# A change to a kernel

A Trainium2 kernel in raw Bass. Each change is traced through the code before it is run; then its result is given, and at the end why.

## The inputs

From the reference program:

~~~python
kernel_name = 'mk_gnn_ffn_d2_gnn_r8_f85f87'
~~~

The reference program's inputs, by name, type and shape:

~~~text
x: float32 [6250, 256]
src: int32 [200000]
dst: int32 [200000]
L0_gnn_W: float32 [256, 8, 32]
L0_gnn_att_src: float32 [8, 32]
L0_gnn_att_dst: float32 [8, 32]
L0_gnn_bias: float32 [256]
L0_ffn_gamma: float32 [256]
L0_ffn_beta: float32 [256]
L0_ffn_Wr: float32 [256, 8]
L0_ffn_br: float32 [8]
L0_ffn_W1: float32 [8, 256, 512]
L0_ffn_b1: float32 [8, 512]
L0_ffn_W2: float32 [8, 512, 256]
L0_ffn_b2: float32 [8, 256]
L1_gnn_W_f: float32 [128, 256]
L1_gnn_W_b: float32 [128, 256]
L1_gnn_bias_param: float32 [256]
L1_ffn_gate_w: float32 [256, 8]
L1_ffn_gate_b: float32 [8]
L1_ffn_w1: float32 [8, 256, 1024]
L1_ffn_b1: float32 [8, 1024]
L1_ffn_w2: float32 [8, 1024, 256]
L1_ffn_b2: float32 [8, 256]
~~~

## The kernel

This version passes the check below. Parts that the changes do not touch are left out, as marked.

~~~python
from contextlib import ExitStack
import concourse.bass as bass
from concourse import mybir
F32 = mybir.dt.float32
BF16 = mybir.dt.bfloat16
I32 = mybir.dt.int32
ALU = mybir.AluOpType
ACT = mybir.ActivationFunctionType
AX = mybir.AxisListType
P = 128
EPS = 1e-5
NEG_BIG = -1.0e38
CH = 16
# ... lines 14 to 20 left out
BLK = 256
# ... lines 22 to 26 left out
    def __init__(self, x, src, gat_W, w1, w2):
        self.N, self.D = x.shape
        self.E = src.shape[0]
        self.H = gat_W.shape[1]
        self.HD = gat_W.shape[2]
        self.NT = -(-self.N // P)
        self.TAIL = self.N - (self.NT - 1) * P
        self.NX1, self.F1 = w1.shape[0], w1.shape[2]
        self.NX2, self.F2 = w2.shape[0], w2.shape[2]
        self.CAP = -(-5 * self.N // (4 * self.NX2))
        self.CT = -(-self.CAP // P)
        self.HW = self.HD + 1
        self.W = self.H * self.HW + 1
        self.G1 = (2 * self.N + self.NX1 * (TOK1 - 1)) // TOK1
        self.G2 = self.NX2 * -(-self.CAP // TOK2)
        self.ROWS = self.NT * P
        self.BLOCKS = -(-self.E // BLK)
        self.BG = -(-(self.BLOCKS + 1) // P)
        self.PARTS = -(-self.E // P)
        self.PG = -(-self.PARTS // P)
        self.BATCH = -(-(self.BLOCKS + self.NT) // STEPS)
        self.SG = -(-(self.BATCH * STEPS + STEPS) // P)
        self.SUPER = 2 * -(-(self.PARTS + self.N) // (2 * P))
        assert self.ROWS > self.N and self.PG * P <= self.BG * P * (BLK // P)
        assert self.NT == GROUP * GROUP
        self.G1 += self.G1 % 2
        self.G2 += self.G2 % 2
        assert self.D == 2 * P and self.NT % GROUP == 0
class Core:
    def __init__(self, nc, ctx):
        self.nc, self.ctx = nc, ctx
        self.used = []
    def sem(self, name):
        self.used.append(self.nc.alloc_semaphore(name))
        return self.used[-1]
# ... lines 62 to 65 left out
    def sems(self, name, n):
        return [self.sem(f"{name}_{j}") for j in range(n)]
    def sb(self, ctx, name, shape, dt=F32):
        return ctx.enter_context(self.nc.sbuf_tensor(name, shape, dt))
    def ps(self, ctx, name, shape, dt=F32):
        return ctx.enter_context(self.nc.psum_tensor(name, shape, dt))
    def dram(self, name, shape, dt=F32):
        return self.nc.dram_tensor(name, shape, dt, kind="Internal").ap()
class Chain:
    def __init__(self, eng, sem, start=0):
        self.eng, self.sem, self.n = eng, sem, start
    def mark(self, ins):
        ins.then_inc(self.sem, 1)
        self.n = self.n + 1
    def link(self, ins):
        self.mark(ins)
        self.eng.wait_ge(self.sem, self.n)
# ... lines 83 to 85 left out
    def __init__(self, nc, engine, row, depth, lag, top):
        self.nc, self.engine, self.row, self.depth, self.lag, self.top = nc, engine, row, depth, lag, top
        self.at = {}
# ... lines 89 to 97 left out
def staged(eng, steps, stages, depth, tables=()):
    def tick(i, j):
        for s, stage in stages:
            back, slot = (0, j - s) if j >= s else (1, j - s + depth)
            if not isinstance(i, int):
                stage(i - back, slot, i * depth + (j - s), False)
            elif 0 <= i * depth + j - s < steps:
                stage(i - back, slot, i * depth + j - s, i == back)
    def fetch(i):
        for table in tables:
            table.fetch(i)
    rounds = steps // depth
    for i in range(2):
        fetch(i)
        for j in range(depth):
            tick(i, j)
    with eng.Fori(2, rounds) as i:
        fetch(i)
        for j in range(depth):
            tick(i, j)
    if any(lag for lag, _ in stages):
        fetch(rounds)
    for j in range(max(lag for lag, _ in stages)):
        tick(rounds, j)
# ... lines 122 to 125 left out
def setup(k, S, ins, C):
    nc = k.nc
    ld = k.sem("weights_loaded")
# ... lines 129 to 131 left out
    with ExitStack() as ctx:
# ... lines 133 to 138 left out
        pt = k.ps(ctx, "wfb_ps", [P, 4, P])
        block = ctx.enter_context(nc.Block())
        def row(v):
# ... lines 142 to 198 left out
def project_nodes(k, S, C, tag, x_res, rhs, n_out, out_sb, xn_all=None, load_x=None, affine=None, zeroed=(), xn_rows=None):
# ... lines 200 to 206 left out
    tp = k.sem(f"{tag}_rows_transposed")
# ... lines 208 to 213 left out
    with ExitStack() as ctx:
# ... lines 215 to 220 left out
        xn = k.sb(ctx, f"{tag}_xn", [P, GROUP, S.D])
        xT = k.sb(ctx, f"{tag}_xT", [P, GROUP, 2, P])
        pt = k.ps(ctx, f"{tag}_pt", [P, 2, 512])
# ... lines 224 to 228 left out
        def _(sp):
            if load_x is not None:
                sp.wait_ge(xl, 1)
                full, tail = rows_of(load_x, S)
                for g in range(S.NT // GROUP):
                    hi = min((g + 1) * GROUP, S.NT - 1)
# ... lines 235 to 330 left out
                def transpose(j):
                    pe.wait_ge(ln, g * ops + (head + (j + 1) * per_row))
                    if j >= 2:
                        pe.wait_ge(tc, g * GROUP + (j - 1))
                    for c in range(2):
                        last = pe.transpose(pt[:, j % 2, c * P:(c + 1) * P], xn[:, j, c * P:(c + 1) * P],
                                            C.ident[:, :])
                    last.then_inc(tp, 1)
# ... lines 339 to 354 left out
def store_gat_tables(k, S, C, pr, T):
# ... lines 356 to 358 left out
    with ExitStack() as ctx:
        rest = k.sb(ctx, "terms_rest", [P, S.NT, S.H])
        block = ctx.enter_context(nc.Block())
        @block.sync
        def _(sp):
            sp.wait_ge(ca, 3)
            for i in range(S.NT // GROUP):
                a, b = i * GROUP, (i + 1) * GROUP
                sp.dma_start(T.h[a * P:b * P, :].rearrange("(i p) d -> p i d", p=P), pr[:, a:b, 0:S.W]).then_inc(st, 16)
# ... lines 368 to 379 left out
def edge_lists(k, S, ins, T):
    nc = k.nc
    BG = S.BG
    full = S.E // (BLK * P)
    rest = S.BLOCKS - 1 - full * P
    tail = S.E - (S.BLOCKS - 1) * BLK
    assert full == BG - 1 and 0 < rest < P - 1 and 0 < tail < BLK
    pd = k.sem("edge_pads_written")
    ld = k.sem("edge_lists_loaded")
    ch = k.sem("edge_lists_chain")
    st = k.sem("edge_lists_stored")
    with ExitStack() as ctx:
# ... lines 392 to 400 left out
        hi = k.sb(ctx, "src_hi", [P, BG * BLK], BF16)
        lo = k.sb(ctx, "src_lo", [P, BG * BLK], BF16)
        block = ctx.enter_context(nc.Block())
        src, dst = ins["src"], ins["dst"]
        at = full * P * BLK
# ... lines 406 to 409 left out
        def _(pool):
            pool.memset(si[:, full, :], FAR_SRC).then_inc(pd, 1)
            pool.memset(di[:, full, :], FAR_DST).then_inc(pd, 1)
            pool.memset(di[0:1, 0, 0:1], -1).then_inc(pd, 1)
# ... lines 414 to 427 left out
        def _(sp):
            sp.wait_ge(pd, 3)
            for out, data in loads:
                sp.dma_start(out, data, allow_slow_non_contiguous=True).then_inc(ld, 16)
# ... lines 432 to 441 left out
            for n, out, data in stores:
                sp.wait_ge(ch, n)
                sp.dma_start(out, data).then_inc(st, 16)
            sp.wait_ge(st, 16 * len(stores))
        @block.vector
        def _(dve):
# ... lines 448 to 450 left out
            dve.wait_ge(pd, 3)
            dve.wait_ge(ld, 16 * len(loads))
# ... lines 453 to 461 left out
            c.mark(dve.scalar_tensor_tensor(out=flat(low), in0=flat(hi_i), scalar=-float(P), in1=flat(si),
                                            op0=ALU.mult, op1=ALU.add))
            c.mark(dve.scalar_tensor_tensor(out=val[:, :, :], in0=di[:, :, own], scalar=float(S.NT), in1=hi_i[:, :, :],
# ... lines 465 to 515 stand in the diff
    zr = k.sem("zeros_written")
    ch = k.sem("tables_chain")
    io = k.sem("tables_iota")
    rr = k.sem("step_rows_counted")
    bp = k.sem("step_rows_spread")
    bs = k.sem("step_blocks_ready")
# ... lines 522 to 528 left out
    bi = k.sem("unit_parts_ready")
    ub = k.sem("unit_first_spread")
    ws = k.sem("step_windows_stored")
    sg = k.sems("step_rows_gathered", SG)
    sd = k.sem("step_rows_local")
    sv = k.sem("step_rows_stored")
# ... lines 535 to 545 stand in the diff
        e0 = k.sb(ctx, "block_first_window", [1, NB], I32)
        e1 = k.sb(ctx, "block_last_window", [1, NB], I32)
        gf = k.sb(ctx, "window_first", [1, NB])
        gl_f = k.sb(ctx, "window_last", [1, NB])
        row = k.sb(ctx, "step_count_rows", [1, 2, NB])
# ... lines 551 to 558 left out
        sb = k.sb(ctx, "step_block", [P, SG])
# ... lines 560 to 568 left out
        pc = k.sb(ctx, "part_units_summed", [P, PG])
        pl = k.sb(ctx, "part_places", [P, PG], I32)
# ... lines 571 to 602 stand in the diff
            pieces = []
            if lo:
                pieces.append((out[0:1, lo:PG], bass.AP(tensor=dst.tensor, offset=first + lo * P, ap=[[PG * P, 1], [P, PG - lo], [1, 1]])[:, :, 0]))
                pieces.append((out[1:rows, :], bass.AP(tensor=dst.tensor, offset=first + PG * P, ap=[[PG * P, rows - 1], [P, PG], [1, 1]])[:, :, 0]))
# ... lines 607 to 616 left out
        def _(sp):
            ends = dst[0:(NB - 1) * BLK].rearrange("(a b e) -> a b e", a=1, e=BLK)
            last = dst[(NB - 1) * BLK:S.E].rearrange("(a e) -> a e", a=1)
            sp.dma_start(d0[:, 0:NB - 1], ends[:, :, 0], allow_slow_non_contiguous=True).then_inc(ld, 16)
            sp.dma_start(d1[:, 0:NB - 1], ends[:, :, BLK - 1], allow_slow_non_contiguous=True).then_inc(ld, 16)
            sp.dma_start(d0[:, NB - 1:NB], last[:, 0:1]).then_inc(ld, 16)
            sp.dma_start(d1[:, NB - 1:NB], last[:, S.E - (NB - 1) * BLK - 1:]).then_inc(ld, 16)
            sp.wait_ge(pd, 1)
            for out, data in part_loads:
# ... lines 626 to 632 stand in the diff
            sp.wait_ge(us, 16 * PG)
            sp.dma_start(us_r[:, :, :], T.steps[0:NQ * P, :].rearrange("(s p) c -> p s c", p=P),
                         allow_slow_non_contiguous=True).then_inc(ur, 16)
            for j in range(SG):
# ... lines 637 to 643 left out
                                 allow_slow_non_contiguous=True).then_inc(sv, 16)
                sp.wait_ge(xc, j + 1)
# ... lines 646 to 658 stand in the diff
            pool.memset(pe_i[:, 1, :], 1).then_inc(io, 1)
            pool.memset(pe_i[:, 2, :], 0).then_inc(io, 1)
            pool.wait_ge(io, 3)
            pool.memset(pe_i[0:1, 2, 0:1], -1).then_inc(pd, 1)
# ... lines 663 to 665 left out
            for j in range(PG):
                pool.indirect_dma_start(
                    out=T.steps[:, :], out_offset=bass.IndirectOffsetOnAxis(ap=pl[:, j:j + 1], axis=0),
                    in_=pv[:, j, :], in_offset=None).then_inc(us, 16)
            pool.wait_ge(bs, 1)
            for j in range(SG):
# ... lines 672 to 684 stand in the diff
            dve.memset(zero[:, :], 0.0).then_inc(zr, 1)
            c.mark(dve.memset(zrow[:, :], 0.0))
            c.mark(dve.memset(row[:, :, :], 0.0))
# ... lines 688 to 692 left out
            dve.wait_ge(pd, 1)
# ... lines 694 to 699 left out
            dve.nop(nofuse=True).then_inc(ut, 1)
            dve.wait_ge(ld, 64)
# ... lines 702 to 711 left out
            dve.nop(nofuse=True).then_inc(rr, 1)
# ... lines 713 to 715 left out
            dve.nop(nofuse=True).then_inc(ui, 1)
# ... lines 717 to 726 left out
            c.link(dve.tensor_tensor(sw[:, :], kn[:, 0:SG], ss[:, :], ALU.subtract))
            c.link(dve.tensor_scalar(sw[:, :], sw[:, :], float(S.NT - 1), None, ALU.min))
# ... lines 729 to 742 stand in the diff
                                              pg[:, A_COL:A_COL + 2 * NQ].rearrange("p (s c) -> p c s", c=2)[:, a, :], 0.0,
# ... lines 744 to 761 stand in the diff
            c.link(dve.tensor_scalar(w_i[:, :], w_i[:, :], P.bit_length() - 1, None, ALU.arith_shift_right))
            c.mark(dve.tensor_copy(C.swin[:, :], w_i[0:1, :]))
# ... lines 764 to 767 left out
        def _(pe):
# ... lines 769 to 775 left out
            for j in range(SG):
                pe.wait_ge(sg[j], 16)
                if j >= 1:
                    pe.wait_ge(xc, j)
# ... lines 780 to 813 stand in the diff
    NB = S.BATCH
    RING = 4
    FEATS = W - 1
# ... lines 817 to 824 left out
    li = k.sems("gat_sources_loaded", RING)
    lg = k.sems("gat_flags_loaded", RING)
    lt = k.sems("gat_targets_loaded", 2)
    ga = k.sems("gat_rows_gathered", RING)
# ... lines 829 to 833 left out
    vr = k.sem("gat_dst_terms_read")
# ... lines 835 to 838 left out
    cs = k.sem("gat_tile_carries_ready")
# ... lines 840 to 850 left out
    with ExitStack() as ctx:
# ... lines 852 to 885 left out
        def until(eng, sem, value):
            if not isinstance(value, int) or value > 0:
                eng.wait_ge(sem, value)
# ... lines 889 to 902 left out
        def _(sp):
            sp.dma_start(tab[:, :], T.window.rearrange("(b k) -> b k", b=1)).then_inc(wt, 16)
            def turn(n):
                sp.wait_ge(ot, n + 1)
                sp.nop(nofuse=True)
                until(sp, oc, n)
                sp.nop(nofuse=True)
                sp.dma_start_transpose(ob[:, :, :], oT[:, :, :].rearrange("p t e -> p (t e)")).then_inc(tr, 16)
            def slot(n, i, a):
# ... lines 912 to 918 left out
                sp.dma_start(idx[:, b, :], T.idx[bass.ds(n, 1), :, :].rearrange("a p t -> p (a t)")).then_inc(li[b], 16)
# ... lines 920 to 925 left out
                sp.dma_start(lst[:, b, :, :], T.least[:, bass.ds(n * TILES, TILES)].partition_broadcast(H)).then_inc(lg[b], 16)
# ... lines 927 to 933 left out
        def _(pool):
            pool.iota(sel_i[:, :], pattern=[[H, TILES]], base=0, channel_multiplier=-1).then_inc(io, 1)
            def slot(n, i, a):
# ... lines 937 to 942 left out
                for t in range(TILES):
                    pool.indirect_dma_start(
                        out=g[:, b, t, :], out_offset=None, in_=T.h[:, :],
                        in_offset=bass.IndirectOffsetOnAxis(ap=idx[:, b, t:t + 1], axis=0)).then_inc(ga[b], 16)
            rounds(pool, slot, 0)
        @block.scalar
        def _(act):
# ... lines 950 to 970 left out
            def onehots(n, a):
                b = a % RING
                if a >= RING:
                    act.wait_ge(sc, n * STEPS - STEPS * (RING - 1))
                act.wait_ge(tr, n * 16 + 16)
                nc.scalar.copy(o[:, b, :, :], ob[:, :, :]).then_inc(oc, 1)
# ... lines 977 to 1117 left out
        def _(pe):
# ... lines 1119 to 1122 left out
            def factors(j, a):
# ... lines 1124 to 1127 left out
                first = o[0:1, a % RING, 0, :]
# ... lines 1129 to 1197 left out
def gat_finish(k, S, C, acc, x_res, x_dram):
    nc = k.nc
    NT, H, HD, HW, D = S.NT, S.H, S.HD, S.HW, S.D
    NG = NT // GROUP
# ... lines 1202 to 1211 left out
        last = NG - 1
# ... lines 1213 to 1251 left out
        for at in range(0, flat.shape[1], ZCOLS):
# ... lines 1253 to 1256 left out
def gnn_split(k, S, C, T, z, x_res, zb3):
    nc = k.nc
    NG, W = S.NT // GROUP, S.D
# ... lines 1260 to 1300 left out
            def rest(out, data, n, g):
                dve.wait_ge(pc, 3 * g + n)
                dve.tensor_tensor(out[:, :, 0:P], data[:, :, 0:P], zf3[:, g % 2, :, n - 1, :], ALU.subtract)
                return dve.tensor_tensor(out[:, :, P:2 * P], data[:, :, P:2 * P], zb3[:, at(g), n - 1, :], ALU.subtract)
# ... lines 1305 to 1334 left out
def gnn_dense(k, S, C, T, z, x_res, zb3, acc):
    nc = k.nc
    NT, NQ, NC = S.NT, S.SUPER, CHUNKS
# ... lines 1338 to 1342 left out
    HITS = 2
    PAIRS = CHUNK * DUO // HITS
# ... lines 1345 to 1361 left out
    with ExitStack() as ctx:
# ... lines 1363 to 1375 left out
        py = k.ps(ctx, "back_ps", [P, 512])
# ... lines 1377 to 1396 left out
            def load(q):
                if q >= SLOTS:
                    sp.wait_ge(oh, NC // DUO * (q - SLOTS + 1))
                sp.dma_start(ct[:, q % SLOTS, :, :].rearrange("p a u -> p (a u)"), T.codes[q, :, :])\
                  .then_inc(cl[q % SLOTS], 16)
            def turn(q):
                sp.wait_ge(ae, NC * (q + 1))
                if q:
                    sp.wait_ge(te, 16 * q)
                if q >= SLOTS:
                    sp.wait_ge(yf, PARTS * ((q - SLOTS) // 2 + 1))
                sp.dma_start_transpose(AV[:, q % SLOTS, :].rearrange("p (h n) -> p h n", h=NT),
                                       AT[:, q % 2, :, :].rearrange("p h v -> p (h v)")).then_inc(te, 16)
# ... lines 1410 to 1416 left out
        def _(pool):
            pool.iota(i2_i[:, :], pattern=[[1, 2 * P]], base=0, channel_multiplier=0).then_inc(io, 1)
            for s in range(NQ):
# ... lines 1420 to 1422 left out
                pool.indirect_dma_start(
                    out=zfv[:, s % SLOTS, :], out_offset=None, in_=T.zf3[:, :],
                    in_offset=bass.IndirectOffsetOnAxis(ap=C.vnode[:, s:s + 1], axis=0)).then_inc(zg[r % 2], 16)
        @block.vector
        def _(dve):
# ... lines 1428 to 1433 left out
            def onehots(q, r, k, c):
                n = c // DUO % SLOTS
                if c == 0:
                    dve.wait_ge(cl[k % SLOTS], r * 16 + 16)
                until(dve, bu, q * NC + (c + DUO - DUO * SLOTS))
                at = slice(CHUNK * c, CHUNK * (c + DUO))
                for out, w, a in ((ol, P, 1), (oj, NT, 0)):
                    shape = [P, PAIRS, w, HITS]
                    last = dve.tensor_tensor(out[:, n, :, :, :],
                                             ct[:, k % SLOTS, a, at].rearrange("p (u t) -> p u t", t=HITS).unsqueeze(2)
                                             .to_broadcast(shape),
                                             io_b[:, 0:w, :].unsqueeze(1).to_broadcast(shape), ALU.is_equal)
                last.then_inc(oh, 1)
# ... lines 1447 to 1466 left out
            def sums(q, k, c):
                if c == 1 and 2 <= k <= NQ + 1:
                    add_back(q, k)
                if c % 2 and c <= 2 * HALF - 1 and 3 <= k <= NQ + 2:
                    add_front(q, k, c)
                if c == 2 * HALF and 1 <= k <= NQ:
                    sum_back(q, k)
# ... lines 1474 to 1496 left out
        def _(pe):
# ... lines 1498 to 1525 left out
            def front(q, r, k, c):
# ... lines 1527 to 1529 left out
                chunk, first = front_at(k, c)
# ... lines 1531 to 1549 left out
def gnn_finish(k, S, C, T, z, acc, x_res):
    nc = k.nc
    NT = S.NT
    PER = 4
    parts = [(a, min(a + PER, NT)) for a in range(0, NT, PER)]
    xl = k.sems("residual_loaded", NT // GROUP)
    tp = k.sem("front_turned")
# ... lines 1557 to 1559 left out
    with ExitStack() as ctx:
        yfT = z[:, :, :].rearrange("p n d -> p (n d)")[:, NT * P:2 * NT * P]
        y = k.sb(ctx, "front_scaled_sb", [P, 2, PER, P])
        pt = k.ps(ctx, "front_turn_ps", [P, 2, PER, P])
# ... lines 1564 to 1579 left out
        def _(dve):
            for n, (a, b) in enumerate(parts):
                shape = [P, b - a, P]
# ... lines 1583 to 1602 left out
def route(k, S, C, tag, tok, logits, bias, choices, n_exp, capacity, src_of, dst_of, weight, gtab):
    nc = k.nc
    NT, X = S.NT, n_exp
    groups = S.G1 if capacity is None else S.G2
# ... lines 1607 to 1615 left out
    RING = 4
    with ExitStack() as ctx:
# ... lines 1618 to 1636 left out
        gc = k.sb(ctx, f"{tag}_gcmp", [P, groups, X])
        gw = k.sb(ctx, f"{tag}_gw", [P, groups])
        sl_i = k.sb(ctx, f"{tag}_slot_int", [P, NT], I32)
        hi = k.sb(ctx, f"{tag}_slot_tile", [P, choices, NT])
        lo = k.sb(ctx, f"{tag}_slot_lane", [P, choices, NT])
# ... lines 1642 to 1649 left out
        pt = k.ps(ctx, f"{tag}_total_ps", [P, 512])
# ... lines 1651 to 1657 left out
        def _(dve):
# ... lines 1659 to 1670 left out
            if choices == 2:
# ... lines 1672 to 1678 left out
                dve.nop(nofuse=True).then_inc(ex, 1)
# ... lines 1680 to 1684 left out
            else:
                c.link(tt(pv[:, :, :], lg[:, :, :], wide(mx[:, 0, :]), ALU.subtract))
                dve.nop(nofuse=True).then_inc(ex, 1)
# ... lines 1688 to 1696 left out
            dve.nop(nofuse=True).then_inc(mr, 1)
# ... lines 1698 to 1747 left out
            dve.wait_ge(ou, choices * NT)
# ... lines 1749 to 1766 left out
        def _(pe):
# ... lines 1768 to 1770 left out
            pe.matmul(pt[:, 0:NT * X], C.ones[:, :], flat, start=True, stop=True).then_inc(rk, 1)
            for m in range(choices * NT):
# ... lines 1773 to 1779 stand in the diff
    D = S.D
    wl = k.sems(f"{tag}_weights_loaded", 2)
    xl = k.sems(f"{tag}_rows_loaded", 2)
    tp = k.sem(f"{tag}_rows_turned")
# ... lines 1784 to 1788 left out
    ys = k.sems(f"{tag}_out_stored", 2)
    with ExitStack() as ctx:
# ... lines 1791 to 1795 left out
        xT = k.sb(ctx, f"{tag}_rows_T", [P, 2, 2, tok])
        hT = k.sb(ctx, f"{tag}_hidden", [P, FC, tok])
        yo = k.sb(ctx, f"{tag}_out_rows", [P, 2, Q, D])
# ... lines 1799 to 1804 stand in the diff
            def load(i, b, t, first):
                e = expert_of(sp, t)
                if not first:
                    sp.wait_ge(yc, (t - 1) * Q)
                    sp.nop(nofuse=True)
                sp.dma_start(w1s[:, b, :, :], w1[bass.ds(e, 1), :, :].rearrange("a (c p) f -> p (a c) f", p=P)).then_inc(wl[b], 16)
# ... lines 1811 to 1817 stand in the diff
                if t >= 2:
                    pool.wait_ge(tp, 2 * (t - 1))
                for q in range(Q):
                    pool.indirect_dma_start(
                        out=xr[:, t % 2, q, :], out_offset=None, in_=xn[:, :],
                        in_offset=bass.IndirectOffsetOnAxis(ap=src_of[:, t * Q + q:t * Q + q + 1], axis=0)).then_inc(xl[t % 2], 16)
            def put(t):
                pool.wait_ge(yc, (t + 1) * Q)
                for q in range(Q):
                    pool.indirect_dma_start(
                        out=y[:, :], out_offset=bass.IndirectOffsetOnAxis(ap=dst_of[:, t * Q + q:t * Q + q + 1], axis=0),
                        in_=yo[:, t % 2, q, :], in_offset=None).then_inc(ys[t % 2], 16)
# ... lines 1830 to 1835 stand in the diff
                pool.wait_ge(ys[b], 16 * Q * (groups // 2))
        @block.tensor
        def _(pe):
            def turn(i, b, t, first):
                pe.wait_ge(xl[b], i * (16 * Q) + 16 * Q)
                if not (first and b == 0):
                    pe.wait_ge(tc, t * 2)
                for c in range(2):
                    for q in range(Q):
                        last = pe.transpose(px[:, c, q * P:(q + 1) * P], xr[:, b, q, c * P:(c + 1) * P], C.ident[:, :])
                    last.then_inc(tp, 1)
            def hidden(i, b, t, first):
# ... lines 1848 to 1856 left out
            def outs(i, b, t, first):
                pe.wait_ge(hc, t * FC + FC)
                for q in range(Q):
                    if not (first and b == 0 and q < 2):
                        pe.wait_ge(yc, t * Q + (q - 1))
                    for f in range(FC):
# ... lines 1863 to 1869 stand in the diff
                for f in range(FC):
                    act.wait_ge(hp, t * FC + (f + 1))
# ... lines 1872 to 1878 stand in the diff
                for c in range(2):
                    dve.wait_ge(tp, t * 2 + (c + 1))
                    if not first:
                        dve.wait_ge(hp, (t - 1) * FC)
                    dve.tensor_copy(xT[:, b, c, :], px[:, c, 0:tok]).then_inc(tc, 1)
            def outs(i, b, t, first):
                if not first:
                    dve.wait_ge(ys[b], i * (16 * Q))
# ... lines 1887 to 1893 stand in the diff
    parts = NT // GROUP
    gt = k.sems(f"{tag}_rows_taken", parts)
# ... lines 1896 to 1899 left out
    with ExitStack() as ctx:
# ... lines 1901 to 1906 left out
        def load(eng):
            for g in range(parts):
                for n in range(choices):
                    own = rows[n * S.ROWS:(n + 1) * S.ROWS, :].rearrange("(i p) d -> p i d", p=P)
                    at = slice(g * GROUP, (g + 1) * GROUP)
                    eng.dma_start(y[:, n, at, :], own[:, at, :]).then_inc(gt[g], 16)
        @block.vector
        def _(dve):
            c = Chain(dve, ch)
            shape = [P, GROUP, D]
            if guard:
                c.link(dve.memset(lim[:, :], 0.0))
            for g in range(parts):
                at = slice(g * GROUP, (g + 1) * GROUP)
                for n in range(choices):
                    dve.wait_ge(wd, g * choices + n + 1)
# ... lines 1923 to 1929 left out
                    ins = dve.tensor_tensor(x_res[:, at, :], x_res[:, at, :], v, ALU.add)
                    if n == choices - 1:
                        ins.then_inc(dn, 1)
# ... lines 1933 to 1935 left out
        def _(act):
            for g in range(parts):
                act.wait_ge(gt[g], 16 * choices)
# ... lines 1939 to 1966 left out
def gnn_moe_kernel(nc, ins, out):
    S = Shapes(ins["x"], ins["src"], ins["L0_gnn_W"], ins["L0_ffn_W1"], ins["L1_ffn_w1"])
    NT, D, H = S.NT, S.D, S.H
    with ExitStack() as top:
        k = Core(nc, top)
        C, T = Namespace(), Namespace()
        C.ident = k.sb(top, "ident", [P, P])
        C.ones = k.sb(top, "ones", [P, P])
        C.iota = k.sb(top, "iota", [P, P])
        C.upper = k.sb(top, "upper", [P, P])
        C.lower = k.sb(top, "lower", [P, P])
        C.wiota = k.sb(top, "wiota", [P, NT])
        C.eps = k.sb(top, "eps", [P, 1])
        C.one = k.sb(top, "one", [P, 1])
        C.waug = k.sb(top, "w_aug", [P, 2, D + 2 * H])
        C.wfb = k.sb(top, "w_fb", [P, 2, D])
        C.wr = k.sb(top, "w_router", [P, 2, S.NX1])
        C.wg = k.sb(top, "w_gate", [P, 2, S.NX2])
        C.br = k.sb(top, "b_router", [P, S.NX1])
        C.bg = k.sb(top, "b_gate", [P, S.NX2])
        C.gat_bias = k.sb(top, "gat_bias", [P, D])
        C.gnn_bias = k.sb(top, "gnn_bias", [P, D])
        C.gamma = k.sb(top, "gamma", [P, D])
        C.beta = k.sb(top, "beta", [P, D])
        C.in_deg = k.sb(top, "in_deg", [P, NT])
        C.out_deg = k.sb(top, "out_deg", [P, NT])
# ... lines 1993 to 1998 stand in the diff
        T.zf3 = k.dram("zf_piece_rows", [NT * P, 3 * P], BF16)
        T.gnn = k.dram("gnn_part_rows", [S.BG * P * SUB, 2 * P])
        T.gat = k.dram("gat_block_rows", [S.BG * P, 4 * BLK])
        T.idx = k.dram("gat_batch_sources", [S.SG * P // STEPS, P, TILES], I32)
        T.local = k.dram("gat_step_targets", [S.SG * P, BLK], BF16)
        T.flags = k.dram("gat_tile_flags", [S.SG * P * SUB, 2 * P])
        T.least = k.dram("gat_tile_least", [2, S.SG * P * SUB])
        T.window = k.dram("gat_step_windows", [S.SG * P], I32)
        T.hi = k.dram("source_his", [P, S.BG * BLK], BF16)
        T.lo = k.dram("source_los", [P, S.BG * BLK], BF16)
        T.steps = k.dram("unit_steps", [(S.SUPER + 1) * P, 2])
        T.codes = k.dram("unit_codes", [S.SUPER, P, 2 * P], BF16)
        T.xn = k.dram("normal_rows", [S.ROWS, D])
        T.y1 = k.dram("moe1_rows_out", [2 * S.ROWS + S.G1 * TOK1, D])
        T.y2 = k.dram("moe2_rows_out", [S.ROWS + S.G2 * TOK2, D])
# ... lines 2014 to 2020 left out
        with ExitStack() as gat:
            C.adst = k.sb(gat, "a_dst_pieces", [P, NT, 3 * H], BF16)
            with ExitStack() as ctx:
                x0 = k.sb(ctx, "x_in", [P, NT, D])
                pr = k.sb(ctx, "gat_products", [P, NT, D + 2 * H])
                project_nodes(k, S, C, "gat", x0, C.waug, D + 2 * H, pr, load_x=ins["x"], zeroed=[T.y1[0:2 * S.ROWS, :], T.y2[0:S.ROWS, :]])
                store_gat_tables(k, S, C, pr, T)
# ... lines 2028 to 2034 stand in the diff
                weight = k.sb(ctx, f"{tag}_weight", [P, choices, NT])
                gtab = k.sb(ctx, f"{tag}_group_expert", [1, groups], I32)
                with ExitStack() as inner:
                    xn = k.sb(inner, f"{tag}_xn_all", [P, NT, D])
                    logits = k.sb(inner, f"{tag}_raw_logits", [P, NT, X])
                    project_nodes(k, S, C, tag, x_res, rhs, X, logits, xn_all=xn, affine=affine, xn_rows=T.xn)
                    route(k, S, C, tag, tok, logits, bias, choices, X, capacity, src_of, dst_of, weight, gtab)
                per = groups // X
                if capacity is None:
                    def expert_of(eng, t):
                        return eng.value_load(gtab[0:1, bass.ds(t, 1)], min_val=0, max_val=X - 1)
                else:
# ... lines 2047 to 2056 stand in the diff
            project_nodes(k, S, C, "gnn", x_res, C.wfb, D, z)
            gnn_split(k, S, C, T, z, x_res, zb3)
            acc = k.sb(ctx, "back_acc", [P, NT + 1, P])
            gnn_dense(k, S, C, T, z, x_res, zb3, acc)
# ... lines 2061 to 2067 stand in the diff
        "L1_ffn_b2"]
def kernel(**inputs):
    import numpy as np
# ... lines 2071 to 2073 left out
    arrays, ins = {}, {}
    for name in _INS:
        a = np.ascontiguousarray(inputs[name])
        arrays["in_" + name] = a
        ins[name] = nc.dram_tensor("in_" + name, a.shape, mybir.dt.from_np(a.dtype), kind="ExternalInput").ap()
    shape = inputs["x"].shape
# ... lines 2080 to 2083 left out
~~~

## The check

Each version is built for the chip and then run in the instruction-level simulator with its race detector on. The run must end, and the outputs must be finite and agree with the reference within bounds. A version can fail by a data race, a semaphore race, a deadlock, NaN or inf, wrong values, a read of memory that it has not written, or a refusal by the build. The simulator fills memory that was never written with NaN and refuses most reads of bytes that still belong to an earlier tile. The race detector takes semaphore waits and drains, with what follows from them, as order. Queue order serves between TensorE's matmuls and transposes, except in the row-tile case below; on another engine it does not order a compute instruction's write after an earlier compute instruction's read, whatever the distance. It also counts as data races, when nothing orders them, two engines on one PSUM bank and 32-partition quadrant, reads included; two matmuls from different row tiles of one tiling mode into one bank and quadrant; and two Pool instructions in which different Q7 cores both read or both write the same 16 partitions, the cores being counted from each operand's start partition. A wait on an engine's compute instruction covers its earlier compute instructions. Most reads of SBUF or PSUM bytes last written under another tensor's name are refused, padding included.

## Change 1, to the kernel above

~~~diff
--- before.py
+++ after.py
@@ -465,51 +465,119 @@
                                             op0=ALU.mult, op1=ALU.add))
             dve.tensor_scalar(flat(fs), flat(fs), NEG_BIG, None, ALU.mult)
             c.mark(dve.tensor_scalar(flat(fe), flat(fe), NEG_BIG, None, ALU.mult))
-class SourceCount:
-    def __init__(self, k, S, C, T, ctx, out):
-        self.S, self.C, self.T, self.out = S, C, T, out
+class DenseTables:
+    def __init__(self, k, S, C, T, ctx):
+        self.nc, self.S, self.C, self.T = k.nc, S, C, T
         self.steps = S.BG * BLK // CH
+        self.extra = 3
+        assert self.steps == 2 * S.G1 and S.SUPER == S.G1 + 2 * self.extra
         self.ld = k.sem("count_lists_loaded")
         self.tb = k.sem("count_table_ready")
         self.co = k.sem("count_onehots_ready")
         self.cu = k.sem("count_onehots_used")
+        self.rg = k.sems("part_rows_gathered", 2)
+        self.cr = k.sem("codes_local")
+        self.tp = k.sem("codes_turned")
+        self.tc = k.sem("codes_copied")
+        self.cs = k.sems("codes_stored", 2)
         self.hi = k.sb(ctx, "count_hi", [P, S.BG * BLK], BF16)
         self.lo = k.sb(ctx, "count_lo", [P, S.BG * BLK], BF16)
         self.io = k.sb(ctx, "count_iota", [P, P, 2], BF16)
         self.ohl = k.sb(ctx, "count_onehot_lo", [P, 2, CH // 2, P, 2], BF16)
         self.ohh = k.sb(ctx, "count_onehot_hi", [P, 2, CH // 2, S.NT, 2], BF16)
-    def load(self, eng):
-        eng.dma_start(self.hi[:, :], self.T.hi[:, :]).then_inc(self.ld, 16)
-        eng.dma_start(self.lo[:, :], self.T.lo[:, :]).then_inc(self.ld, 16)
+        self.vr = k.sb(ctx, "part_rows", [P, 2, 2, P])
+        self.row = k.sb(ctx, "codes_out", [P, 2, 2 * P], BF16)
+        self.pd = k.ps(ctx, "source_counts_ps", [P, 512])
+        self.pt = k.ps(ctx, "codes_ps", [P, 512])
+    def codes_of(self, i, b, t):
+        if isinstance(t, int):
+            return [(n, n % 2, n // 2) for n in (range(3 * t, 3 * t + 3) if t < self.extra else [t + 2 * self.extra])]
+        return [(t + 2 * self.extra, b, i + self.extra)]
+    def load(self, sp):
+        sp.dma_start(self.hi[:, :], self.T.hi[:, :]).then_inc(self.ld, 16)
+        sp.dma_start(self.lo[:, :], self.T.lo[:, :]).then_inc(self.ld, 16)
+    def store(self, sp):
+        def stage(i, b, t, first):
+            for n, m, r in self.codes_of(i, b, t):
+                sp.wait_ge(self.tc, n + 1)
+                sp.nop(nofuse=True)
+                sp.dma_start(self.T.codes[bass.ds(n, 1), :, :].rearrange("a p c -> p (a c)"), self.row[:, m, :])\
+                  .then_inc(self.cs[m], 16)
+        return stage
+    def stored(self, sp):
+        for m in range(2):
+            sp.wait_ge(self.cs[m], 16 * (self.S.SUPER // 2))
+    def gather(self, pool, t):
+        for n, m, r in self.codes_of(0, 0, t):
+            if n >= 2:
+                pool.wait_ge(self.tp, n - 1)
+            pool.indirect_dma_start(
+                out=self.vr[:, m, :, :].rearrange("p a e -> p (a e)"), out_offset=None, in_=self.T.gnn[:, :],
+                in_offset=bass.IndirectOffsetOnAxis(ap=self.C.vpart[:, n:n + 1], axis=0)).then_inc(self.rg[m], 16)
     def table(self, dve):
         dve.tensor_copy(self.io[:, :, :], self.C.iota[:, :].unsqueeze(2).to_broadcast([P, P, 2])).then_inc(self.tb, 1)
         dve.wait_ge(self.tb, 1)
         dve.wait_ge(self.ld, 32)
-    def onehots(self, dve, t):
-        if t >= 2:
-            dve.wait_ge(self.cu, t - 1)
-        at = slice(t * CH, (t + 1) * CH)
+    def onehots(self, dve, n, j):
+        if not isinstance(n, int) or n >= 2:
+            dve.wait_ge(self.cu, n - 1)
         for out, data, w in ((self.ohl, self.lo, P), (self.ohh, self.hi, self.S.NT)):
             shape = [P, CH // 2, w, 2]
-            last = dve.tensor_tensor(out[:, t % 2, :, :, :],
-                                     data[:, at].rearrange("p (u t) -> p u t", t=2).unsqueeze(2).to_broadcast(shape),
+            last = dve.tensor_tensor(out[:, j, :, :, :],
+                                     data[:, bass.ds(n * CH, CH)].rearrange("p (u t) -> p u t", t=2).unsqueeze(2).to_broadcast(shape),
                                      self.io[:, 0:w, :].unsqueeze(1).to_broadcast(shape), ALU.is_equal)
         last.then_inc(self.co, 1)
-    def sums(self, pe, pd, t):
-        pe.wait_ge(self.co, t + 1)
-        for j in range(CH):
-            last = pe.matmul(pd, self.ohl[:, t % 2, j // 2, :, j % 2], self.ohh[:, t % 2, j // 2, :, j % 2],
-                             start=t == 0 and j == 0, stop=t == self.steps - 1 and j == CH - 1)
+    def compare(self, dve):
+        def stage(i, b, t, first):
+            if not isinstance(t, int) or t >= 1:
+                for j in range(2):
+                    self.onehots(dve, t * 2 + (j - 2), j)
+            for n, m, r in self.codes_of(i, b, t):
+                dve.wait_ge(self.rg[m], r * 16 + 16)
+                dve.tensor_scalar(self.vr[:, m, 0, :], self.vr[:, m, 0, :], self.C.vcode[:, bass.ds(n, 1)], None,
+                                  ALU.subtract).then_inc(self.cr, 1)
+        return stage
+    def sums(self, pe, n, j):
+        pe.wait_ge(self.co, n + 1)
+        for c in range(CH):
+            last = pe.matmul(self.pd[:, 0:self.S.NT], self.ohl[:, j, c // 2, :, c % 2], self.ohh[:, j, c // 2, :, c % 2],
+                             start=isinstance(n, int) and n == 0 and c == 0,
+                             stop=isinstance(n, int) and n == self.steps - 1 and c == CH - 1)
         last.then_inc(self.cu, 1)
-    def keep(self, dve, pd):
+    def turn(self, pe):
+        def stage(i, b, t, first):
+            if not isinstance(t, int) or t >= 1:
+                for j in range(2):
+                    self.sums(pe, t * 2 + (j - 2), j)
+            for n, m, r in self.codes_of(i, b, t):
+                pe.wait_ge(self.cr, n + 1)
+                if not isinstance(n, int) or n >= 1:
+                    pe.wait_ge(self.tc, n)
+                for a in range(2):
+                    last = pe.transpose(self.pt[:, a * P:(a + 1) * P], self.vr[:, m, a, :], self.C.ident[:, :])
+                last.then_inc(self.tp, 1)
+        return stage
+    def copy(self, act):
+        def stage(i, b, t, first):
+            for n, m, r in self.codes_of(i, b, t):
+                act.wait_ge(self.tp, n + 1)
+                if not isinstance(n, int) or n >= 2:
+                    act.wait_ge(self.cs[m], r * 16)
+                self.nc.scalar.copy(self.row[:, m, :], self.pt[:, 0:2 * P]).then_inc(self.tc, 1)
+        return stage
+    def rest(self, dve, pe):
+        for eng, step in ((dve, self.onehots), (pe, self.sums)):
+            if eng is not None:
+                for j in range(2):
+                    step(eng, self.steps - 2 + j, j)
+    def keep(self, dve):
         dve.wait_ge(self.cu, self.steps)
-        return dve.tensor_scalar(self.out[:, :], pd, 1.0, None, ALU.add)
+        dve.tensor_scalar(self.C.in_deg[:, :], self.pd[:, 0:self.S.NT], 1.0, None, ALU.add)
 def edge_tables(k, S, C, ins, T):
     nc = k.nc
     NB, NQ, SG = S.BLOCKS, S.SUPER, S.SG
     PB, PG, W = S.PARTS, S.PG, S.NT
     GS = P // STEPS
-    RING = 16
     ld = k.sem("block_ends_loaded")
     ul = k.sem("part_ends_loaded")
     pd = k.sem("part_pads_written")
@@ -535,11 +603,6 @@
     xp = k.sem("step_sources_turned")
     xc = k.sem("step_sources_copied")
     xs = k.sem("step_sources_stored")
-    rg = k.sems("part_rows_gathered", RING)
-    cr = k.sem("codes_local")
-    tp = k.sem("codes_turned")
-    tc = k.sem("codes_copied")
-    cs = k.sem("codes_stored")
     with ExitStack() as ctx:
         d0 = k.sb(ctx, "block_first", [1, NB], I32)
         d1 = k.sb(ctx, "block_last", [1, NB], I32)
@@ -571,32 +634,21 @@
         us_r = k.sb(ctx, "unit_steps_rows", [P, NQ, 2])
         uf = k.sb(ctx, "unit_column_sums", [P, 2, NQ + 1])
         ug = k.sb(ctx, "unit_sums", [P, 2, NQ])
-        bk_i = k.sb(ctx, "unit_part_int", [P, NQ], I32)
-        gc = k.sb(ctx, "unit_node_code", [P, NQ])
         w_i = k.sb(ctx, "super_window_int", [P, NQ], I32)
         w_f = k.sb(ctx, "super_window_f", [P, NQ])
         sr = k.sb(ctx, "step_rows", [P, SG, 4, SUB, P])
         sl = k.sb(ctx, "step_local", [P, SG, BLK], BF16)
         lm = k.sb(ctx, "step_least", [P, SG, 2, SUB])
         sx = k.sb(ctx, "step_sources", [P, SG, P, SUB], I32)
-        vr = k.sb(ctx, "part_rows", [P, RING, 2, P])
-        co = k.sb(ctx, "codes_out", [P, NQ, 2 * P], BF16)
-        count = SourceCount(k, S, C, T, ctx, C.in_deg)
         pw = k.ps(ctx, "step_rows_ps", [P, 4, 512])
         pg = k.ps(ctx, "unit_sums_ps", [P, 512])
         px = k.ps(ctx, "step_sources_ps", [P, SUB, P])
-        pt = k.ps(ctx, "codes_ps", [P, 2, 512])
         block = ctx.enter_context(nc.Block())
         dst = ins["dst"]
         half = -(-NB // 2)
         cuts = [(a, min(a + half, NB)) for a in (0, half)]
         A_OFF, A_SUM, A_COL, A_WIN = 0, 8, 8 + 2 * NQ, 8 + 4 * NQ
         assert A_WIN + NQ <= 512
-        early = 2 * SG
-        late = count.steps - early
-        def counted(m):
-            return range(2 * m, 2 * m + 2) if m < SG else \
-                range(early + (m - SG) * late // NQ, early + (m - SG + 1) * late // NQ)
         def ends_of(first, n, out):
             rows, rest = n // PG, n % PG
             lo = -(-max(-first, 0) // P)
@@ -626,7 +678,6 @@
                 sp.dma_start(out, data, allow_slow_non_contiguous=True).then_inc(ul, 16)
             sp.wait_ge(zr, 1)
             sp.dma_start(T.steps.rearrange("(p f) c -> p (f c)", p=P), zero[:, :]).then_inc(zd, 16)
-            count.load(sp)
             sp.wait_ge(bs, 1)
             sp.dma_start(T.window.rearrange("(j p) -> p j", p=P), sw_i[:, :],
                          allow_slow_non_contiguous=True).then_inc(ws, 16)
@@ -646,13 +697,9 @@
                 for m in range(GS):
                     sp.dma_start(T.idx[j * GS + m, :, :],
                                  sx[:, j, m * STEPS:(m + 1) * STEPS, :].rearrange("p k t -> p (k t)")).then_inc(xs, 16)
-            for s in range(NQ):
-                sp.wait_ge(tc, s + 1)
-                sp.dma_start(T.codes[s, :, :], co[:, s, :]).then_inc(cs, 16)
             sp.wait_ge(ws, 16)
             sp.wait_ge(sv, 16 * 5 * SG)
             sp.wait_ge(xs, 16 * GS * SG)
-            sp.wait_ge(cs, 16 * NQ)
         @block.gpsimd
         def _(pool):
             pool.memset(pe_i[:, 0, :], -5).then_inc(io, 1)
@@ -672,13 +719,6 @@
                 pool.indirect_dma_start(
                     out=sr[:, j, :, :, :].rearrange("p a t e -> p (a t e)"), out_offset=None, in_=T.gat[:, :],
                     in_offset=bass.IndirectOffsetOnAxis(ap=sb_i[:, j:j + 1], axis=0)).then_inc(sg[j], 16)
-            pool.wait_ge(bi, 1)
-            for s in range(NQ):
-                if s >= RING:
-                    pool.wait_ge(tp, s - RING + 1)
-                pool.indirect_dma_start(
-                    out=vr[:, s % RING, :, :].rearrange("p a e -> p (a e)"), out_offset=None, in_=T.gnn[:, :],
-                    in_offset=bass.IndirectOffsetOnAxis(ap=bk_i[:, s:s + 1], axis=0)).then_inc(rg[s % RING], 16)
         @block.vector
         def _(dve):
             c = Chain(dve, ch)
@@ -729,14 +769,11 @@
             c.mark(dve.tensor_copy(sw_i[:, :], sw[:, :]))
             c.link(dve.tensor_scalar(s0[:, :], sw[:, :], float(P), None, ALU.mult))
             dve.nop(nofuse=True).then_inc(bs, 1)
-            count.table(dve)
             for j in range(SG):
                 dve.wait_ge(sg[j], 16)
                 c.mark(dve.tensor_reduce(lm[:, j, :, :], sr[:, j, 2:4, :, :], AX.X, ALU.min))
                 dve.tensor_scalar(sl[:, j, :], sr[:, j, 1, :, :].rearrange("p t e -> p (t e)"), s0[:, j:j + 1], None,
                                   ALU.subtract).then_inc(sd, 1)
-                for t in counted(j):
-                    count.onehots(dve, t)
             dve.wait_ge(uc, 1)
             for a in range(2):
                 c.link(dve.tensor_tensor_scan(uf[:, a, 1:NQ + 1], zero[:, 0:NQ],
@@ -744,18 +781,11 @@
                                               ALU.add, ALU.add))
             c.link(dve.tensor_tensor(ug[:, :, :], pg[:, A_SUM:A_SUM + 2 * NQ].rearrange("p (s c) -> p c s", c=2),
                                      uf[:, :, 0:NQ], ALU.add))
-            c.link(dve.tensor_scalar(bk_i[:, :], ug[:, 0, :], 1.0, None, ALU.subtract))
+            c.mark(dve.tensor_scalar(C.vpart[:, :], ug[:, 0, :], 1.0, None, ALU.subtract))
             c.link(dve.tensor_tensor(ug[:, 1, :], kn[:, :], ug[:, 1, :], ALU.subtract))
             c.link(dve.tensor_scalar(ug[:, 1, :], ug[:, 1, :], float(S.ROWS - 1), None, ALU.min))
-            c.link(dve.tensor_scalar(gc[:, :], ug[:, 1, :], float(W), None, ALU.mult))
+            c.link(dve.tensor_scalar(C.vcode[:, :], ug[:, 1, :], float(W), None, ALU.mult))
             dve.nop(nofuse=True).then_inc(bi, 1)
-            for s in range(NQ):
-                dve.wait_ge(rg[s % RING], 16 * (s // RING + 1))
-                dve.tensor_scalar(vr[:, s % RING, 0, :], vr[:, s % RING, 0, :], gc[:, s:s + 1], None,
-                                  ALU.subtract).then_inc(cr, 1)
-                for t in counted(SG + s):
-                    count.onehots(dve, t)
-            c.mark(count.keep(dve, pw[:, 0, 0:S.NT]))
             dve.wait_ge(ub, 1)
             c.mark(dve.tensor_copy(C.vnode[:, :], ug[:, 1, :]))
             c.link(dve.tensor_copy(w_i[:, :], pg[:, A_WIN:A_WIN + NQ]))
@@ -780,34 +810,19 @@
                 for t in range(SUB):
                     last = pe.transpose(px[:, t, :], sr[:, j, 0, t, :], C.ident[:, :])
                 last.then_inc(xp, 1)
-                if j == 0:
-                    pe.wait_ge(bs, 1)
-                for t in counted(j):
-                    count.sums(pe, pw[:, 0, 0:S.NT], t)
             pe.wait_ge(ur, 16)
             steps = us_r[:, :, :].rearrange("p s c -> p (s c)")
             pe.wait_ge(ui, 1)
             pe.matmul(pg[:, A_SUM:A_SUM + 2 * NQ], C.upper[:, :], steps, start=True, stop=False)
             pe.matmul(pg[:, A_SUM:A_SUM + 2 * NQ], C.ident[:, :], steps, start=False, stop=True)
             pe.matmul(pg[:, A_COL:A_COL + 2 * NQ], C.ones[:, :], steps, start=True, stop=True).then_inc(uc, 1)
-            for s in range(NQ):
-                pe.wait_ge(cr, s + 1)
-                if s >= 2:
-                    pe.wait_ge(tc, s - 1)
-                for a in range(2):
-                    last = pe.transpose(pt[:, s % 2, a * P:(a + 1) * P], vr[:, s % RING, a, :], C.ident[:, :])
-                last.then_inc(tp, 1)
-                for t in counted(SG + s):
-                    count.sums(pe, pw[:, 0, 0:S.NT], t)
+            pe.wait_ge(bi, 1)
             pe.matmul(pg[:, A_WIN:A_WIN + NQ], C.ones[0:1, :], ug[0:1, 1, :], start=True, stop=True).then_inc(ub, 1)
         @block.scalar
         def _(act):
             for j in range(SG):
                 act.wait_ge(xp, j + 1)
                 nc.scalar.copy(sx[:, j, :, :].rearrange("p k t -> p t k"), px[:, :, :]).then_inc(xc, 1)
-            for s in range(NQ):
-                act.wait_ge(tp, s + 1)
-                nc.scalar.copy(co[:, s, :], pt[:, s % 2, 0:2 * P]).then_inc(tc, 1)
 def gat_edges(k, S, C, T, acc):
     nc = k.nc
     H, HD, HW, W, NT = S.H, S.HD, S.HW, S.W, S.NT
@@ -1773,7 +1788,7 @@
                 pe.wait_ge(oh, m + 1)
                 pe.matmul(pi[:, :], ol[:, m % RING, :], ot[:, m % RING, :], start=m == 0,
                           stop=m == choices * NT - 1).then_inc(ou, 1)
-def experts(k, S, C, tag, tok, groups, F, func, xn, y, src_of, dst_of, w1, b1, w2, b2, expert_of):
+def experts(k, S, C, tag, tok, groups, F, func, xn, y, src_of, dst_of, w1, b1, w2, b2, expert_of, tables):
     nc = k.nc
     FC = F // P
     Q = tok // P
@@ -1799,6 +1814,7 @@
         px = k.ps(ctx, f"{tag}_turn_ps", [P, 2, 512])
         ph = k.ps(ctx, f"{tag}_hidden_ps", [P, 2, 512])
         py = k.ps(ctx, f"{tag}_out_ps", [P, 2, 512])
+        side = DenseTables(k, S, C, tables, ctx) if tables is not None else None
         block = ctx.enter_context(nc.Block())
         @block.sync
         def _(sp):
@@ -1811,7 +1827,12 @@
                 sp.dma_start(b1s[:, b, :], b1[bass.ds(e, 1), :].rearrange("a (p c) -> p (a c)", p=P)).then_inc(wl[b], 16)
                 sp.dma_start(w2s[:, b, :, :], w2[bass.ds(e, 1), :, :].rearrange("a (p c) d -> p (a c) d", p=P)).then_inc(wl[b], 16)
                 sp.dma_start(b2s[:, b, :], b2[bass.ds(e, 1), :].rearrange("a d -> (a d)").partition_broadcast(P)).then_inc(wl[b], 16)
-            staged(sp, groups, [(0, load)], 2)
+            if side is None:
+                staged(sp, groups, [(0, load)], 2)
+            else:
+                side.load(sp)
+                staged(sp, groups, [(0, load), (2, side.store(sp))], 2)
+                side.stored(sp)
         @block.gpsimd
         def _(pool):
             def take(t):
@@ -1830,6 +1851,8 @@
             for t in range(groups + 2):
                 if t < groups:
                     take(t)
+                if side is not None and t < groups:
+                    side.gather(pool, t)
                 if t >= 2:
                     put(t - 2)
             for b in range(2):
@@ -1863,7 +1886,11 @@
                         last = pe.matmul(py[:, q % 2, 0:D], hT[:, f, q * P:(q + 1) * P], w2s[:, b, f, :],
                                          start=f == 0, stop=f == FC - 1)
                     last.then_inc(yp, 1)
-            staged(pe, groups, [(1, hidden), (0, turn), (1, outs)], 2)
+            if side is None:
+                staged(pe, groups, [(1, hidden), (0, turn), (1, outs)], 2)
+            else:
+                staged(pe, groups, [(1, hidden), (0, turn), (1, outs), (1, side.turn(pe))], 2)
+                side.rest(None, pe)
         @block.scalar
         def _(act):
             def hidden(i, b, t, first):
@@ -1872,7 +1899,10 @@
                     if f == 0 and not (first and b == 0):
                         act.wait_ge(yp, t * Q)
                     nc.scalar.activation(hT[:, f, :], ph[:, f % 2, 0:tok], func, bias=b1s[:, b, f:f + 1]).then_inc(hc, 1)
-            staged(act, groups, [(0, hidden)], 2)
+            if side is None:
+                staged(act, groups, [(0, hidden)], 2)
+            else:
+                staged(act, groups, [(0, hidden), (1, side.copy(act))], 2)
         @block.vector
         def _(dve):
             def turned(i, b, t, first):
@@ -1887,7 +1917,13 @@
                 for q in range(Q):
                     dve.wait_ge(yp, t * Q + (q + 1))
                     dve.tensor_tensor(yo[:, b, q, :], py[:, q % 2, 0:D], b2s[:, b, :], ALU.add).then_inc(yc, 1)
-            staged(dve, groups, [(0, turned), (1, outs)], 2)
+            if side is None:
+                staged(dve, groups, [(0, turned), (1, outs)], 2)
+            else:
+                side.table(dve)
+                staged(dve, groups, [(0, turned), (1, outs), (0, side.compare(dve))], 2)
+                side.rest(dve, None)
+                side.keep(dve)
 def combine(k, S, tag, choices, weight, rows, x_res, guard, out):
     nc = k.nc
     NT, D = S.NT, S.D
@@ -1993,6 +2029,8 @@
         C.dinv = k.sb(top, "inv_root_degrees", [P, 2, NT])
         C.vnode = k.sb(top, "vrow_nodes", [P, S.SUPER], I32)
         C.vlocal = k.sb(top, "vrow_local", [P, S.SUPER])
+        C.vpart = k.sb(top, "vrow_part", [P, S.SUPER], I32)
+        C.vcode = k.sb(top, "vrow_node_code", [P, S.SUPER])
         C.swin = k.sb(top, "super_window", [1, S.SUPER], I32)
         T.h = k.dram("h_rows", [NT * P, S.W])
         T.x = k.dram("residual_rows", [NT * P, D])
@@ -2028,7 +2066,7 @@
             gat_edges(k, S, C, T, acc)
         gat_finish(k, S, C, acc, x_res, ins["x"])
         k.recycle()
-        def moe(tag, tok, rhs, bias, choices, X, capacity, affine, groups, F, func, y, w, guard, store):
+        def moe(tag, tok, rhs, bias, choices, X, capacity, affine, groups, F, func, y, w, guard, store, tables):
             with ExitStack() as ctx:
                 src_of = k.sb(ctx, f"{tag}_slot_source", [P, groups * tok // P], I32)
                 dst_of = k.sb(ctx, f"{tag}_slot_target", [P, groups * tok // P], I32)
@@ -2047,10 +2085,10 @@
                     def expert_of(eng, t):
                         assert per == 2
                         return t // 2
-                experts(k, S, C, tag, tok, groups, F, func, T.xn, y, src_of, dst_of, *w, expert_of)
+                experts(k, S, C, tag, tok, groups, F, func, T.xn, y, src_of, dst_of, *w, expert_of, tables)
                 combine(k, S, tag, choices, weight, y, x_res, guard, store)
         moe("moe1", TOK1, C.wr, C.br, 2, S.NX1, None, (C.gamma, C.beta), S.G1, S.F1, ACT.Gelu, T.y1,
-            (ins["L0_ffn_W1"], ins["L0_ffn_b1"], ins["L0_ffn_W2"], ins["L0_ffn_b2"]), False, None)
+            (ins["L0_ffn_W1"], ins["L0_ffn_b1"], ins["L0_ffn_W2"], ins["L0_ffn_b2"]), False, None, T)
         with ExitStack() as ctx:
             z = k.sb(ctx, "gnn_z", [P, NT, D])
             zb3 = k.sb(ctx, "zb_pieces", [P, NT, 3, P], BF16)
@@ -2061,7 +2099,7 @@
             gnn_finish(k, S, C, T, z, acc, x_res)
         k.recycle()
         moe("moe2", TOK2, C.wg, C.bg, 1, S.NX2, S.CAP, None, S.G2, S.F2, ACT.Relu, T.y2,
-            (ins["L1_ffn_w1"], ins["L1_ffn_b1"], ins["L1_ffn_w2"], ins["L1_ffn_b2"]), True, out)
+            (ins["L1_ffn_w1"], ins["L1_ffn_b1"], ins["L1_ffn_w2"], ins["L1_ffn_b2"]), True, out, None)
 _INS = ["x", "src", "dst", "L0_gnn_W", "L0_gnn_att_src", "L0_gnn_att_dst", "L0_gnn_bias", "L0_ffn_gamma",
         "L0_ffn_beta", "L0_ffn_Wr", "L0_ffn_br", "L0_ffn_W1", "L0_ffn_b1", "L0_ffn_W2", "L0_ffn_b2", "L1_gnn_W_f",
         "L1_gnn_W_b", "L1_gnn_bias_param", "L1_ffn_gate_w", "L1_ffn_gate_b", "L1_ffn_w1", "L1_ffn_b1", "L1_ffn_w2",
~~~

### Trace

1. Hunks in order.
 - `SourceCount` becomes `DenseTables`. It has its own semaphores `rg` (2), `cr`, `tp`, `tc`, `cs` (2), SBUF `vr`, `row`, `hi`, `lo`, `io`, `ohl`, `ohh`, and PSUM `pd`, `pt`.
 - `edge_tables` loses semaphores `rg`, `cr`, `tp`, `tc`, `cs`, buffers `bk_i`, `gc`, `vr`, `co`, the PSUM `pt`, `counted`, the code gathers, the transposes, the copies and the stores.
 - `C.vpart` and `C.vcode` take the place of `bk_i` and `gc`. PE gains `pe.wait_ge(bi, 1)`.
 - `experts` gains `tables` and `side`. SP gains a lag 2 stage, PE a lag 1 stage, ACT a lag 1 stage and DVE a lag 0 stage. Pool gains `side.gather(pool, t)` between `take` and `put`.
 - `moe` passes `T` for moe1 and `None` for moe2.

2. Removed waits in `edge_tables`. PE formerly reached the A_WIN matmul only after `cr`, which DVE raised after `bi`. Is `ug[0:1, 1, :]` still ordered before that matmul reads it? DVE writes `ug[:, 1, :]` through `c.link`, links `C.vcode`, and then the nop raises `bi`. The new `pe.wait_ge(bi, 1)` covers the read. DVE's reads of `pg` (A_SUM, A_COL) also lie before `bi`, so PE's write into that bank does not meet them, and DVE reads A_WIN only after `ub`.

3. `C.vpart` is written under `c.mark`. The later links wait for higher counts of the same chain, and the block ends before `experts` begins. The name is allocated on `top`, int32, width S.SUPER. The writer comes before the reader, and all columns `0:NQ` are written.

4. PSUM in moe1 `experts`: `px` 2 banks, `ph` 2, `py` 2, `pd` 1 and `pt` 1. That makes 8 banks of 2 KiB, exactly the 16 KiB per partition. No two tensors share a bank.

5. Count matmuls: `start` is true only at n = 0, c = 0. The one-hots for n = 0, 1 are issued at t = 1, which is static in both the DVE lag 0 stage and the PE lag 1 stage. `rest` covers the last two. DVE's `onehots` waits on `cu >= n - 1`, so slot j has been consumed two units back. The accumulation group has `pd` to itself.

6. The index map of `codes_of`: t = 0 gives 0,1,2; t = 1 gives 3,4,5; t = 2 gives 6,7,8; t = 3 gives 9. For dynamic t = 2i + b, n = 2i + b + 6, so m = b and r = n // 2 = i + 3. This agrees with the static form from t = 3 onward. The last t = G1 - 1 gives n = G1 + 5 = SUPER - 1.

7. Pool's first trips, in program order:
 - t = 0: `take(0)` raises `xl[0]`.
 - `side.gather(pool, 0)` covers n = 0, 1, 2. Codes 0 and 1 go out at once. For n = 2, `pool.wait_ge(self.tp, n - 1)` needs side `tp >= 1`.
 - Only afterwards, at t = 1, does `take(1)` run and raise `xl[1]`.

 Question: can PE raise side `tp` to 1 before `take(1)` has been issued?

8. PE's first trips through `staged(pe, groups, [(1, hidden), (0, turn), (1, outs), (1, side.turn(pe))], 2)`:
 - tick(0, 0): only the lag 0 stage is in range, so `turn` with t = 0 runs. It waits on `xl[0] >= 16*Q`, which `take(0)` meets.
 - tick(0, 1): `hidden` t = 0, then `turn` with i = 0, b = 1, t = 1, then `outs` t = 0, then `side.turn` t = 0.
 - `turn` t = 1 begins with `pe.wait_ge(xl[b], i * (16 * Q) + 16 * Q)`, that is `xl[1] >= 16*Q`. The only increments of `xl[1]` come from `take` with odd t, the first of them `take(1)`.
 - The first increment of side `tp` is in `side.turn` t = 0, behind that wait on the same stream.

9. The cycle follows. Pool stands at side `tp >= 1` inside `gather(0)` and has not reached `take(1)`. PE stands at `xl[1] >= 16*Q` inside `turn(1)` and has not reached `side.turn(0)`. Both streams are in order, and no other engine raises either semaphore: `self.tp` is incremented only in `DenseTables.turn`, and `xl` only in `take`. Even if the hidden lines of `hidden` pass freely, the two waits remain. The cycle holds on every schedule.

10. Does the expert's own `tp` rescue Pool? `experts` has a local `tp` (`{tag}_rows_turned`), but `gather` waits on `self.tp` (`codes_turned`), a different semaphore. The cycle stands.

11. A remaining place: SP's lag 2 store. With depth 2, peeled i = 0 yields nothing in range and i = 1 yields t = 0, 1. t = 2 falls in `Fori` at i = 2, j = 0, where t is no int. `codes_of` then returns only n = t + 6 = 8, so codes 6 and 7 are never stored.
 - ACT at lag 1 handles t = 2 statically in tick(1, 1): n = 6 and 7 need `cs >= 48`, met by codes 0, 2, 4 and 1, 3, 5.
 - For n = 8 it waits on `cs[0] >= r*16 = 64`, yet only 48 has been raised. The store of n = 8 itself waits on `tc >= 9`, which needs that copy.

 This is a second deadlock, independent of the first. `self.steps == 2 * S.G1` with `steps = 16 * BG` gives G1 >= 8, so the loop does run.

12. Races on the way: `vr` slot m is regathered only after `tp` of n - 2. `row` is rewritten only after the full `cs[m]` count. `pt` is rewritten after `tc >= n`. Each `rg[m]` and `cs[m]` has one DMA in flight at a time. Nothing here fails ahead of the hang.

13. The SBUF total cannot be formed, because the sizes of the expert buffers are left out. The new transposes are fp32 into `pt`, with the SBUF row copy made by ACT, and Pool touches only SBUF and DRAM. These are legal placements.

14. Weighing: the Pool/PE cycle at the first group of moe1 is certain and is met first. The missing stores of codes 6 and 7 would hang the kernel again at n = 8. A build refusal for space is the only rival, and no printed line supports it. The forecast is a deadlock.

Verdict before the run: it deadlocks (chance of passing: 2 in 100).

### Result

The version deadlocked.

~~~text
DeadlockException: Deadlock detected!
simulate(): machine quiescent with 17 timeline(s) still parked — deadlock:
  core 0 I-6029: parked on SemWait { wait: SyncWait { sync_type: semaphore, id: 125, ant_name: Some("moe1_out_ready"), wait_mode: sem_ge_imm, wait_value: Some(2), wait_reg: None }, receive_overhead_ns: 0 }
  core 0 I-6214: parked on SemWait { wait: SyncWait { sync_type: semaphore, id: 135, ant_name: Some("codes_turned"), wait_mode: sem_ge_imm, wait_value: Some(1), wait_reg: None }, receive_overhead_ns: 8 }
  core 0 I-7250: parked on SemWait { wait: SyncWait { sync_type: semaphore, id: 119, ant_name: Some("moe1_rows_loaded_1"), wait_mode: sem_ge_imm, wait_value: Some(32), wait_reg: None }, receive_overhead_ns: 12 }
  core 0 I-7742: parked on SemWait { wait: SyncWait { sync_type: semaphore, id: 122, ant_name: Some("moe1_hidden_product"), wait_mode: sem_ge_imm, wait_value: Some(5), wait_reg: None }, receive_overhead_ns: 4 }
  core 0 I-7881: parked on SemWait { wait: SyncWait { sync_type: semaphore, id: 132, ant_name: Some("part_rows_gathered_0"), wait_mode: sem_ge_imm, wait_value: Some(32), wait_reg: None }, receive_overhead_ns: 7 }
[cut]
~~~

## Trying a fix

Step 9: Pool parks at `codes_turned` 1, PE at `moe1_rows_loaded_1` 32; the message is cut. ACT's `moe1_hidden_product` 5 would next withhold `copy(0)` from PE. Repair: `take(t + 1)` before `gather(t)`, copies before `hidden`, and, for step 11, all extra codes in groups 0 and 1.

~~~diff
--- before.py
+++ after.py
@@ -492,5 +492,6 @@
     def codes_of(self, i, b, t):
         if isinstance(t, int):
-            return [(n, n % 2, n // 2) for n in (range(3 * t, 3 * t + 3) if t < self.extra else [t + 2 * self.extra])]
+            per = self.extra + 1
+            return [(n, n % 2, n // 2) for n in (range(per * t, per * t + per) if t < 2 else [t + 2 * self.extra])]
         return [(t + 2 * self.extra, b, i + self.extra)]
     def load(self, sp):
@@ -1852,6 +1853,6 @@
                 if t < groups:
                     take(t)
-                if side is not None and t < groups:
-                    side.gather(pool, t)
+                if side is not None and 1 <= t <= groups:
+                    side.gather(pool, t - 1)
                 if t >= 2:
                     put(t - 2)
@@ -1903,5 +1904,5 @@
                 staged(act, groups, [(0, hidden)], 2)
             else:
-                staged(act, groups, [(0, hidden), (1, side.copy(act))], 2)
+                staged(act, groups, [(1, side.copy(act)), (0, hidden)], 2)
         @block.vector
         def _(dve):
~~~

Groups 0 and 1 carry codes 0 to 7, and group 2 carries code 8 in both forms, so the looped store skips none. `take(1)` frees PE, and ACT copies code 0 before `hidden(1)`. Copy 2 needs store 0, which follows `load(2)` and so `outs(0)`, reachable once gather 3 sees two turned codes. Each buffer keeps its waits. The left-out lines and the looped form's unexercised counts and addresses remain the risk. Chance of passing: 83 in 100.

The patched version passed the check.

The run confirms that the three hunks together end the hang and give outputs within the bounds; the patched version was not run on a chip. No hunk was tested alone. The patch cures the fault and keeps the side pipeline in the expert loop. It changes Pool's order: `gather(t)` now stands behind `put(t - 2)` and `take(t + 1)`, where those calls exist; from t = 1 on, such a `take(t + 1)` waits on the expert's `tp`.

## Why change 1 failed

The rule comes from the code: two in-order streams hang when each one's wait is raised only behind the other's. The loop form adds a second rule: as `codes_of` returns one code for a t that is no integer, extra items must fall in groups that every lag meets with an integer t. Before the change the code pipeline stood in `edge_tables`, with 16 slots and no expert waits between. A chip would hang too (not run); the Trainium skill's page "Debugging Trainium Hangs" lists unsatisfiable semaphore waits as a cause.

The trace in hindsight. The forecast was right, and for the right cause. Steps 7 to 9 decided it, and the message prints both of their waits.

Step 14 is false in saying that the missing stores "would hang the kernel again at n = 8". With only the Pool cycle gone, n = 1 hangs first: `side.turn` for t = 0 waits for `tc` >= 1, and ACT's copy of code 0 stands behind `hidden` for t = 1, which waits on `hp`. PE raises that in tick(1, 0), after `side.turn`. The trace missed this cycle.

Step 11's fault holds by the code: `cs[0]` stops at 48 against 64 (not run alone). The patched version has none of the three faults. Space, left open in step 13, did not stop the build.

To carry over. When a side pipeline is merged into engines that already run a staged loop, write out the first trips of each engine's stream and check that no wait's increment lies, directly or through other streams, behind a wait fed from later in the waiting stream. Where the looped form does not carry the extra items, check too that every lag's first non-static trip is past all groups that have them.
